# A change to a kernel

A Trainium2 kernel in Tile for eight cores. Each change is traced through the code before it is run; then its result is given, and at the end why.

## The inputs

The reference program's inputs, by name, type and shape, before any split over the cores:

~~~text
x: bfloat16 [2708, 128]
adj: bfloat16 [2708, 2708]
L0_gnn_W: bfloat16 [128, 128]
L0_gnn_b: bfloat16 [128]
L1_gnn_Wq: bfloat16 [1024, 128]
L1_gnn_Wk: bfloat16 [1024, 128]
L1_gnn_Wv: bfloat16 [1024, 128]
L1_gnn_Wo: bfloat16 [128, 1024]
L2_gnn_W_n: bfloat16 [128, 128]
L2_gnn_b_n: bfloat16 [128]
L2_gnn_W_c: bfloat16 [128, 128]
L2_gnn_b_c: bfloat16 [128]
L2_gnn_gamma: bfloat16 [128]
L2_gnn_beta: bfloat16 [128]
L3_gnn_weight: bfloat16 [128, 128]
L3_gnn_bias: bfloat16 [128]
L3_gnn_w1: bfloat16 [128, 256]
L3_gnn_b1: bfloat16 [128]
~~~

## The kernel

This version passes the check below. Parts that the changes do not touch are left out, as marked.

~~~python
from contextlib import ExitStack
import numpy as np
import concourse.bass as bass
import concourse.tile as tile
from concourse import mybir
BF = mybir.dt.bfloat16
F32 = mybir.dt.float32
AF = mybir.ActivationFunctionType
# ... lines 9 to 19 stand in the diff
GROUPS = [list(range(8))]
TAIL0 = N - 32
GRP = [7] * 16 + [8] * 2
KT = []
for _q, _n in enumerate(GRP):
    KT += [(_q, _h) for _h in range(1 if _n == 7 else 2)]
NK = len(KT)
def subset_tables():
    m = np.zeros((128, NK, 128), np.float32)
# ... lines 29 to 31 left out
    for kt, (q, h) in enumerate(KT):
        for r in range(128):
            bits = [(r >> b) & 1 for b in range(7)] + ([h] if GRP[q] == 8 else [])
            for b, v in enumerate(bits):
# ... lines 36 to 38 left out
def tw(i):
    return 128 if i < 21 else 20
def cs(k, t):
    return 677 * (k // 2) + 339 * (k % 2) + 113 * t
def cw(k, t):
    return 112 if (k % 2 == 1 and t == 2) else 113
def input_shard_spec():
    return {}
def kernel(tc, ins, outs):
    nc = tc.nc
    out = outs[0]
    x, adj = ins["x"], ins["adj"]
# ... lines 51 to 58 left out
        mt[c, 112, 3] = 1.0
    mask_d = nc.inline_tensor(mt, name="mask_c")
    m_, mc_, wn_ = subset_tables()
    bft = mybir.dt.np(BF)
    subs_d = nc.inline_tensor(m_.reshape(128, NK * 128).astype(bft), name="subs_c")
    subc_d = nc.inline_tensor(mc_.reshape(128, NK * 128).astype(bft), name="subc_c")
    wn_d = nc.inline_tensor(wn_, name="wn_c")
    tl = np.zeros((128, 16), np.float32)
# ... lines 67 to 73 stand in the diff
    pid = nc.sync.partition_id()
    half = pid & 1
    why = "the core index is below 8"
    own = nc.s_assert_within((pid >> 1) * 677 + half * 339, 0, 2370, skip_runtime_bounds_check_because=why)
    shr = nc.s_assert_within((pid >> 1) * 677 + 338, 0, 2369, skip_runtime_bounds_check_because=why)
    nc.scalar.preload_act_table_set("natural_log_exp_and_others")
    def inv_sqrt_margin(pool, tl, P, T):
        z = pool.tile([P, T], F32, name=f"ism{P}")
        nc.vector.tensor_scalar(out=z[:], in0=tl[:], scalar1=1e-18, scalar2=None, op0=OP.max)
        nc.scalar.activation(out=z[:], in_=z[:], func=AF.Ln)
        nc.scalar.activation(out=z[:], in_=z[:], func=AF.Exp, scale=0.5)
        nz = pool.tile([P, T], F32, name=f"isn{P}")
        nc.vector.tensor_scalar(out=nz[:], in0=tl[:], scalar1=0.0, scalar2=None, op0=OP.is_gt)
        nc.vector.tensor_tensor(out=z[:], in0=z[:], in1=nz[:], op=OP.mult)
        nc.vector.tensor_scalar(out=z[:], in0=z[:], scalar1=1e-8, scalar2=None, op0=OP.add)
        r = pool.tile([P, T], F32, name=f"isr{P}")
        nc.vector.reciprocal(out=r[:], in_=z[:])
        return r
    def load_own(eng, tl, src):
        eng.dma_start(out=tl[:, 0:2, :], in_=src[bass.ds(own, 226), :].rearrange("(t p) d -> p t d", p=113))
        eng.dma_start(out=tl[0:112, 2, :], in_=src[bass.ds(own + 226, 112), :])
        eng.dma_start(out=tl[112:113, 2, :], in_=src[bass.ds(shr, 1), :])
    def layernorm(pool, src, P, T, outt, eps):
        st = pool.tile([P, T, 6], F32, name="ln_st")
        mv = pool.tile([P, T, 2], F32, name="ln_mv")
        rs = pool.tile([P, T], F32, name="ln_rs")
        for t in range(T):
            nc.vector.bn_stats(out=st[:, t, :], in_=src[:, t, :])
            nc.vector.bn_aggr(out=mv[:, t, :], in_=st[:, t, :])
        nc.scalar.activation(out=rs[:], in_=mv[:, :, 1], func=AF.Ln, bias=eps[:P])
        nc.scalar.activation(out=rs[:], in_=rs[:], func=AF.Exp, scale=-0.5)
        for t in range(T):
            nc.vector.tensor_scalar(out=outt[:, t, :], in0=src[:, t, :], scalar1=mv[:, t, 0:1],
                                    scalar2=rs[:, t:t + 1], op0=OP.subtract, op1=OP.mult)
    with tc.tile_pool(name="glob", bufs=1) as G:
        identf = G.tile([128, 128], F32, name="identf")
        ident = G.tile([128, 128], BF, name="ident")
        mk = G.tile([128, 4], F32, name="mk")
        eps = G.tile([128, 1], F32, name="eps")
        x1 = G.tile([113, 3, 128], F32, name="x1")
        nc.sync.dma_start(out=identf[:], in_=ident_d[:])
# ... lines 115 to 357 stand in the diff
                nc.sync.dma_start(out=w[:], in_=ins[nm][:, :])
                wt = S.tile([128, cols // 128, 128], BF, name="wt_" + nm)
                for b in range(cols // 128):
                    ps = pool.tile([128, 128], BF, name="tw", tag="tw")
                    nc.tensor.transpose(ps[:], w[:, b * 128:(b + 1) * 128], ident[:])
                    nc.vector.tensor_copy(out=wt[:, b, :], in_=ps[:])
                return wt
            def load_col(nm):
                v = S.tile([128, 1], BF, name="v_" + nm)
                nc.sync.dma_start(out=v[:], in_=ins[nm][:].unsqueeze(1))
# ... lines 368 to 373 stand in the diff
            nc.vector.tensor_copy(out=xm[:, 0:2, :], in_=x1[:, 0:2, :])
            nc.vector.tensor_scalar(out=xm[:, 2, :], in0=x1[:, 2, :], scalar1=mk[0:113, 2:3], scalar2=None, op0=OP.mult)
            with tc.tile_pool(name="op", bufs=1) as OS, tc.tile_pool(name="opp", bufs=1, space=PSUM) as PO:
                OT = OS.tile([128, WIN * 128], BF, name="OT")
                WT = OS.tile([128, 128, 128], BF, name="WT")
                nc.vector.memset(OT[:], 0.0)
                for g in range(4):
                    lo = 4 * g * N - RG[g] * 128
                    nc.sync.dma_start(out=WT[32 * g:32 * g + 8, :, :], in_=wod[:, :, :])
                    nc.sync.dma_start(out=OT[32 * g:32 * g + 8, lo:lo + 4 * N], in_=od[:, 4 * g * N:4 * (g + 1) * N])
# ... lines 384 to 388 left out
                for s, yy in ((0, yA), (1, yB)):
                    pg = [PO.tile([128, WIN], F32, name=f"pg{g}", tag=f"pg{g}") for g in range(4)]
# ... lines 391 to 394 left out
                    for g in range(4):
                        nc.vector.tensor_tensor(out=yy[:, RG[g]:RG[g] + WIN], in0=pg[g][:], in1=yy[:, RG[g]:RG[g] + WIN], op=OP.add)
                yT = OS.tile([128, 339], F32, name="yT")
                nc.vector.scalar_tensor_tensor(out=yT[:], in0=yA[:, 0:339], scalar=mk[:, 1:2], in1=yB[:, 0:339], op0=OP.mult, op1=OP.add)
                nc.vector.scalar_tensor_tensor(out=yT[:, 0:338], in0=yA[:, 1:339], scalar=mk[:, 0:1], in1=yT[:, 0:338], op0=OP.mult, op1=OP.add)
                nc.vector.scalar_tensor_tensor(out=yT[:, 338:339], in0=yA[:, 0:1], scalar=mk[:, 0:1], in1=yT[:, 338:339], op0=OP.mult, op1=OP.add)
                for t in range(3):
                    ps = PO.tile([113, 128], F32, name="yt", tag="yt")
                    nc.tensor.transpose(ps[:], yT[:, t * 113:(t + 1) * 113], identf[:])
                    nc.vector.tensor_tensor(out=mine[0:113, t * 128:(t + 1) * 128], in0=ps[:], in1=xm[:, t, :], op=OP.add)
            def allgather(dst, src):
                with tc.collective(replica_groups=GROUPS, shared_outs=[dst[:]], sems=1) as cc:
                    (recv,) = cc.sems
                    cc.remote_dma_broadcast_einops(dst[:], src[:], remote_sem=recv, repeat="R p f -> S p R f")
                    cc.wait_inc(recv, 16, acquire=[dst[:]])
            VU = es.enter_context(tc.tile_pool(name="vu", bufs=1))
            x3s = S.tile([113, 24, 128], F32, name="x3s")
            h3 = S.tile([128, NT, 128], BF, name="h3")
            h3T = S.tile([128, NT * 128], BF, name="h3T")
            h3o = S.tile([128, 339], BF, name="h3o")
            h3d = nc.dram_tensor("h3d", [128, N], BF)
# ... lines 416 to 421 left out
            with tc.tile_pool(name="l2", bufs=1) as L, tc.tile_pool(name="l2p", bufs=2, space=PSUM) as PT:
                adjc = L.tile([113, 24, 339], BF, name="adjc")
                for k in range(8):
                    for t in range(3):
                        w = cw(k, t)
                        r0 = cs(k, t)
                        nc.sync.dma_start(out=adjc[0:w, 3 * k + t, 0:338], in_=adj[r0:r0 + w, bass.ds(own, 338)])
                        nc.sync.dma_start(out=adjc[0:w, 3 * k + t, 338:339], in_=adj[r0:r0 + w, bass.ds(shr, 1)])
# ... lines 430 to 432 left out
                h2T = L.tile([128, N], BF, name="h2T")
                x2T = L.tile([128, N], BF, name="x2T")
                hp = L.tile([128, N], F32, name="hp")
# ... lines 436 to 438 left out
                nc.vector.scalar_tensor_tensor(out=zp[96:113, :, 0, 256:384], in0=zp[96:113, :, 1, 256:384], scalar=mk[96:113, 3:4],
                                               in1=zp[96:113, :, 0, 256:384], op0=OP.mult, op1=OP.add)
                zt = zall[0:113].rearrange("p k (t f) -> p (k t) f", t=3)
                layernorm(L, zt, 113, 24, h2, eps)
                nc.vector.tensor_scalar(out=h2[:], in0=h2[:], scalar1=0.0, scalar2=None, op0=OP.max)
                agg = L.tile([113, 3, 128], BF, name="agg")
                aggT = L.tile([128, 339], BF, name="aggT")
                WnT = load_t("L2_gnn_W_n", 128, PT)
                WcT = load_t("L2_gnn_W_c", 128, PT)
                for t in range(3):
                    ps = PT.tile([113, 128], F32, name="ag", tag="mm")
                    for kt in range(24):
                        w = cw(kt // 3, kt % 3)
                        nc.tensor.matmul(ps[:], lhsT=adjc[0:w, kt, t * 113:(t + 1) * 113], rhs=h2[0:w, kt, :],
                                         start=kt == 0, stop=kt == 23)
                    nc.vector.tensor_scalar(out=agg[:, t, :], in0=ps[:], scalar1=ideg[:, t:t + 1], scalar2=None, op0=OP.mult)
                    pt = PT.tile([128, 128], BF, name="tw", tag="tw")
                    nc.tensor.transpose(pt[:, 0:113], agg[:, t, :], ident[0:113, 0:113])
# ... lines 457 to 461 left out
                for kt in range(24):
                    w, c0 = cw(kt // 3, kt % 3), cs(kt // 3, kt % 3)
                    pt = PT.tile([128, 2, 128], BF, name="t2", tag="t2")
# ... lines 465 to 474 left out
                for k in range(8):
                    w, c0 = 339 - k % 2, cs(k, 0)
# ... lines 477 to 493 left out
                for a in range(0, NT, 4):
# ... lines 495 to 499 left out
                    e_ = min(b, 21)
# ... lines 501 to 505 left out
                for a in range(0, NT, 8):
                    b = min(a + 8, NT)
                    pt = PT.tile([128, 8, 128], BF, name="t2", tag="t2")
# ... lines 509 to 514 left out
                for kt in range(24):
                    w, c0 = cw(kt // 3, kt % 3), cs(kt // 3, kt % 3)
                    pt = PT.tile([128, 128], F32, name="t3", tag="mm")
# ... lines 518 to 542 left out
            with tc.tile_pool(name="vp", bufs=2, space=PSUM) as PV:
                for kt in range(NK):
                    for hf in range(2):
                        ps = PV.tile([128, 3, 512], F32, name="vps", tag="vps")
                        for c in range(3):
                            c0 = N0[hf] + c * CH
# ... lines 549 to 563 left out
            with tc.tile_pool(name="l3", bufs=3) as L, tc.tile_pool(name="l3d", bufs=2, space=PSUM) as PD, \
                    tc.tile_pool(name="l3n", bufs=2, space=PSUM) as PN, tc.tile_pool(name="l3s", bufs=1, space=PSUM) as PS:
                sup = PS.tile([128, 339], F32, name="sup")
                for jt in range(NT):
# ... lines 568 to 570 left out
                    for qp in range(9):
# ... lines 572 to 587 left out
                        for s_ in range(2):
                            R = L.tile([128, 339], BF, name="R", tag="R")
# ... lines 590 to 615 left out
~~~

## The check

Each version is built for the chip and then run in the instruction-level simulator with its race detector on. The run must end, and the outputs must be finite and agree with the reference within bounds. A version can fail by a data race, a semaphore race, a deadlock, NaN or inf, wrong values, a read of memory that it has not written, or a refusal by the build. The simulator fills memory that was never written with NaN and refuses most reads of bytes that still belong to an earlier tile. Tile gives a tile its slot at its first write; tiles of one tag take their slots in the order in which the code first writes them, while other ready work may be reordered; a deadlock over slots is found when the kernel is built.

## Change 1, to the kernel above

~~~diff
--- before.py
+++ after.py
@@ -9,11 +9,13 @@
 OP = mybir.AluOpType
 AX = mybir.AxisListType
 PSUM = bass.MemoryType.PSUM
+RIGHT = "right"
 N, D = 2708, 128
 NT = 22
 NH = 16
 CH = 452
 HALF = 3 * CH
+NP = 2 * HALF
 N0 = [0, N - HALF]
 RG = [0, 84, 169, 253]
 WIN = 86
@@ -67,7 +69,9 @@
     tl[np.arange(128) % 32 >= 12, 8:] = 1.0
     tail_d = nc.inline_tensor(tl, name="tail_c")
     vd = nc.dram_tensor("vd", [339 * 1024], BF)
-    qd = nc.dram_tensor("qd", [8, NH * N], BF)
+    qd = nc.dram_tensor("qd", [8, NH * NP], BF)
+    dvec = nc.dram_tensor("dvec", [N], F32)
+    ajd = nc.dram_tensor("ajd", [128, NT * 339], BF)
     kd = nc.dram_tensor("kd", [8, NH * N], BF)
     od = nc.dram_tensor("od", [8, NH * N], BF)
     wod = nc.dram_tensor("wod", [8, 128, 128], BF)
@@ -115,243 +119,289 @@
         nc.sync.dma_start(out=mk[:], in_=mask_d[bass.ds(pid, 1), :, :].rearrange("a p c -> p (a c)"))
         nc.vector.memset(eps[:], 1e-5)
         nc.vector.tensor_copy(out=ident[:], in_=identf[:])
-        with tc.tile_pool(name="attn", bufs=1) as A:
-            expA = A.tile([128, 22, N], BF, name="expA")
+        PCS = [(0, 8), (8, 16), (16, 22)]
+        with ExitStack() as AS:
+            A = AS.enter_context(tc.tile_pool(name="attn", bufs=1))
+            EA = [A.tile([128, b - a, 8, 339], BF, name=f"EA{a}") for a, b in PCS]
             h1T = A.tile([128, 339], BF, name="h1T")
-            with tc.tile_pool(name="sa", bufs=1) as S, tc.tile_pool(name="sab", bufs=3) as SB, \
-                    tc.tile_pool(name="sap", bufs=2, space=PSUM) as PT, \
-                    tc.tile_pool(name="sap2", bufs=1, space=PSUM) as PA:
-                xa = S.tile([128, NT, 128], BF, name="xa")
-                nc.vector.memset(xa[:, 21, :], 0.0)
-                nc.sync.dma_start(out=xa[:, 0:21, :], in_=x[0:2688, :].rearrange("(t p) d -> p t d", p=128))
-                nc.sync.dma_start(out=xa[0:20, 21, :], in_=x[2688:2708, :])
-                xo = S.tile([113, 3, 128], BF, name="xo")
-                load_own(nc.sync, xo, x)
-                W0 = S.tile([128, 128], BF, name="W0")
-                nc.sync.dma_start(out=W0[:], in_=ins["L0_gnn_W"][:, :])
-                b0 = S.tile([1, 128], BF, name="b0")
-                nc.sync.dma_start(out=b0[:], in_=ins["L0_gnn_b"][None, :])
-                one1 = S.tile([1, 128], BF, name="one1")
-                nc.vector.memset(one1[:], 1.0)
-                dall = S.tile([128, NT], F32, name="dall")
-                down = S.tile([113, 3], F32, name="down")
-                nc.vector.memset(dall[:], 1.0)
-                adjTo = G.tile([128, NT, 339], BF, name="adjTo")
-                TCH = [(0, 8), (8, 16), (16, 21), (21, 22)]
+            dg = A.tile([113, 8, 3], F32, name="dg")
+            TS = ExitStack()
+            T = TS.enter_context(tc.tile_pool(name="prep", bufs=1, side=RIGHT, reuse_waits="tile"))
+            PP = TS.enter_context(tc.tile_pool(name="pp", bufs=1, space=PSUM))
+            XS = ExitStack()
+            S = XS.enter_context(tc.tile_pool(name="sa", bufs=1, reuse_waits="tile"))
+            bank = [PP.tile([128, 512], F32, name=f"bank{i_}") for i_ in range(5)]
+            for b_ in bank:
+                nc.vector.memset(b_[:], 0.0)
+            bi = [0]
+            def nbank():
+                bi[0] += 1
+                return bank[bi[0] % 5]
+            def tpt():
+                return PP.tile([128, 8, 128], BF, name="tp", tag="tp", bufs=3)
+            at = [S.tile([113, N], BF, name=f"at{t}") for t in range(3)]
+            for t in range(3):
+                if t < 2:
+                    nc.sync.dma_start(out=at[t][:], in_=adj[bass.ds(own + 113 * t, 113), :])
+                else:
+                    nc.sync.dma_start(out=at[t][0:112, :], in_=adj[bass.ds(own + 226, 112), :])
+                    nc.sync.dma_start(out=at[t][112:113, :], in_=adj[bass.ds(shr, 1), :])
+            xa = S.tile([128, NT, 128], BF, name="xa")
+            nc.gpsimd.memset(xa[:, 21, :], 0.0)
+            nc.scalar.dma_start(out=xa[:, 0:21, :], in_=x[0:2688, :].rearrange("(t p) d -> p t d", p=128))
+            nc.scalar.dma_start(out=xa[0:20, 21, :], in_=x[2688:2708, :])
+            W0 = S.tile([128, 128], BF, name="W0")
+            nc.scalar.dma_start(out=W0[:], in_=ins["L0_gnn_W"][:, :])
+            b0 = S.tile([1, 128], BF, name="b0")
+            nc.scalar.dma_start(out=b0[:], in_=ins["L0_gnn_b"][None, :])
+            one1 = S.tile([1, 128], BF, name="one1")
+            nc.gpsimd.memset(one1[:], 1.0)
+            xo = S.tile([113, 3, 128], BF, name="xo")
+            load_own(nc.sync, xo, x)
+            wld = []
+            for nm in ("L1_gnn_Wv", "L1_gnn_Wk", "L1_gnn_Wq"):
+                w = T.tile([128, 8, 128], BF, name="wl_" + nm)
+                nc.sync.dma_start(out=w[:, 0:4, :], in_=ins[nm][bass.ds(half * 512, 512), :].rearrange("(b p) d -> p b d", p=128))
+                nc.sync.dma_start(out=w[:, 4:8, :], in_=ins[nm][bass.ds(512 - half * 512, 512), :].rearrange("(b p) d -> p b d", p=128))
+                wld.append(w)
+            wo = T.tile([128, 1024], BF, name="wo")
+            nc.sync.dma_start(out=wo[:, 0:512], in_=ins["L1_gnn_Wo"][:, bass.ds(half * 512, 512)])
+            nc.sync.dma_start(out=wo[:, 512:1024], in_=ins["L1_gnn_Wo"][:, bass.ds(512 - half * 512, 512)])
+            zc = T.tile([8, 64], BF, name="zc")
+            nc.gpsimd.memset(zc[:], 0.0)
+            nc.sync.dma_start(out=qd[:, :].rearrange("h (v r) -> h v r", r=678)[:, :, 677:678], in_=zc[:].unsqueeze(2))
+            down = S.tile([113, 3], F32, name="down")
+            adjTo = S.tile([128, NT, 339], BF, name="adjTo")
+            eo = [S.tile([128, b - a, 339], BF, name=f"eo{a}") for a, b in PCS]
+            for t in range(3):
+                nc.vector.tensor_reduce(out=down[:, t:t + 1], in_=at[t][:], axis=AX.X, op=OP.add)
+            diso = inv_sqrt_margin(S, down, 113, 3)
+            ideg = G.tile([113, 3], F32, name="ideg")
+            nc.vector.tensor_scalar(out=ideg[:], in0=down[:], scalar1=0.0, scalar2=None, op0=OP.is_equal)
+            nc.vector.tensor_tensor(out=ideg[:], in0=ideg[:], in1=down[:], op=OP.add)
+            nc.vector.reciprocal(out=ideg[:], in_=ideg[:])
+            nc.gpsimd.memset(adjTo[:, 21, :], 0.0)
+            for pi, (a, b) in enumerate(PCS):
                 for t in range(3):
-                    at = SB.tile([128, N], BF, name="at", tag="at")
-                    if t < 2:
-                        nc.sync.dma_start(out=at[0:113, :], in_=adj[bass.ds(own + 113 * t, 113), :])
+                    cl = slice(t * 113, (t + 1) * 113)
+                    ps = tpt()
+                    for m in range(a, b):
+                        if m < 21:
+                            nc.tensor.transpose(ps[:, m - a, :113], at[t][:, m * 128:m * 128 + 128], ident[0:113, 0:113])
+                        else:
+                            for c in range(4):
+                                nc.tensor.transpose(ps[32 * c:32 * c + 32, m - a, :113], at[t][:, TAIL0:N], ident[0:113, 0:113])
+                    if b == 22:
+                        nc.tensor.transpose(ps[0:20, 6, :113], at[t][:, 2688:N], ident[0:113, 0:113])
+                    nc.scalar.activation(out=eo[pi][:, :, cl], in_=ps[:, 0:b - a, :113], func=AF.Exp, scale=2.0)
+                    e_ = min(b, 21)
+                    nc.vector.tensor_copy(out=adjTo[:, a:e_, cl], in_=ps[:, 0:e_ - a, :113])
+                    if b == 22:
+                        nc.vector.tensor_copy(out=adjTo[0:20, 21, cl], in_=ps[0:20, 6, :113])
+            with tc.collective(replica_groups=GROUPS, shared_outs=[dg[:]] + [e[:] for e in EA], sems=4) as cc:
+                cc.remote_dma_broadcast_einops(dg[:], diso[:], remote_sem=cc.sems[0], repeat="R p f -> S p R f")
+                for pi in range(3):
+                    cc.remote_dma_broadcast_einops(EA[pi][:], eo[pi][:], remote_sem=cc.sems[pi + 1], repeat="R p m c -> S p m R c")
+                cc.wait_inc(cc.sems[0], 16, acquire=[dg[:]])
+                for pi in range(3):
+                    cc.wait_inc(cc.sems[pi + 1], 16, acquire=[EA[pi][:]])
+            nc.sync.dma_start(out=ajd[:, :], in_=adjTo[:].rearrange("p m c -> p (m c)"))
+            h0T = S.tile([128, NT, 128], BF, name="h0T")
+            layernorm(S, xa, 128, NT, xa, eps)
+            for a in range(0, NT, 8):
+                b = min(a + 8, NT)
+                ps = tpt()
+                for m in range(a, b):
+                    nc.tensor.transpose(ps[:, m - a, :], xa[:, m, :], ident[:])
+                nc.vector.tensor_scalar(out=h0T[:, a:b, :], in0=ps[:, 0:b - a, :], scalar1=0.0, scalar2=None, op0=OP.max)
+            dis = S.tile([128, NT], F32, name="dis")
+            nc.gpsimd.memset(dis[:], 1.0)
+            dvv = dvec[:].rearrange("(u r) -> u r", u=4)
+            dgv = dg[:].rearrange("p (u s) t -> p u s t", s=2)
+            nc.sync.dma_start(out=dvv[:, 0:339].rearrange("u (t p) -> p u t", p=113), in_=dgv[:, :, 0, :])
+            nc.scalar.dma_start(out=dvv[:, 339:565].rearrange("u (t p) -> p u t", p=113), in_=dgv[:, :, 1, 0:2])
+            nc.sync.dma_start(out=dvv[:, 565:677].rearrange("u p -> p u"), in_=dgv[0:112, :, 1, 2])
+            nc.sync.dma_start(out=dis[:, 0:21], in_=dvec[0:2688].rearrange("(t p) -> p t", p=128))
+            nc.scalar.dma_start(out=dis[0:20, 21:22], in_=dvec[2688:2708].unsqueeze(1))
+            wT = []
+            for i_ in range(3):
+                ps = tpt()
+                for b in range(8):
+                    nc.tensor.transpose(ps[:, b, :], wld[i_][:, b, :], ident[:])
+                w = T.tile([128, 1024], BF, name=f"wT{i_}")
+                nc.scalar.copy(out=w[:].rearrange("p (b c) -> p b c", b=8), in_=ps[:])
+                wT.append(w)
+            fcs = xa
+            for a in range(0, NT, 4):
+                b = min(a + 4, NT)
+                ps = nbank()[:].rearrange("p (a c) -> p a c", c=128)
+                for m in range(a, b):
+                    nc.tensor.matmul(ps[:, m - a, :], lhsT=h0T[:, m, :], rhs=W0[:], start=True, stop=False)
+                    nc.tensor.matmul(ps[:, m - a, :], lhsT=one1[:, :], rhs=b0[:], start=False, stop=True)
+                nc.vector.tensor_tensor(out=fcs[:, a:b, :], in0=ps[:, 0:b - a, :],
+                                        in1=dis[:, a:b].unsqueeze(2).to_broadcast([128, b - a, 128]), op=OP.mult)
+            for t in range(3):
+                ps = nbank()
+                for m in range(NT):
+                    mw = tw(m)
+                    nc.tensor.matmul(ps[:113, 0:128], lhsT=adjTo[:mw, m, t * 113:(t + 1) * 113], rhs=fcs[:mw, m, :],
+                                     start=m == 0, stop=m == NT - 1)
+                nc.vector.scalar_tensor_tensor(out=x1[:, t, :], in0=ps[:113, 0:128], scalar=diso[:, t:t + 1], in1=xo[:, t, :],
+                                               op0=OP.mult, op1=OP.add)
+            h1 = S.tile([113, 3, 128], BF, name="h1")
+            layernorm(T, x1, 113, 3, h1, eps)
+            ps = tpt()
+            for t in range(3):
+                nc.tensor.transpose(ps[:, t, 0:113], h1[:, t, :], ident[0:113, 0:113])
+            nc.vector.tensor_scalar(out=h1T[:].rearrange("p (t c) -> p t c", t=3), in0=ps[:, 0:3, 0:113],
+                                    scalar1=0.0, scalar2=None, op0=OP.max)
+            hA = T.tile([128, 339], BF, name="hA")
+            hB = T.tile([128, 339], BF, name="hB")
+            nc.gpsimd.memset(hB[:], 0.0)
+            nc.vector.tensor_scalar(out=hA[:], in0=h1T[:], scalar1=mk[:, 1:2], scalar2=None, op0=OP.mult)
+            nc.vector.scalar_tensor_tensor(out=hA[:, 1:339], in0=h1T[:, 0:338], scalar=mk[:, 0:1], in1=hA[:, 1:339],
+                                           op0=OP.mult, op1=OP.add)
+            nc.vector.scalar_tensor_tensor(out=hA[:, 0:1], in0=h1T[:, 338:339], scalar=mk[:, 0:1], in1=hA[:, 0:1],
+                                           op0=OP.mult, op1=OP.add)
+            nc.vector.tensor_copy(out=hB[:, 0:338], in_=h1T[:, 0:338])
+            hX = [hA, hB]
+            vn = T.tile([113, 3, 1024], BF, name="vn")
+            for t in range(3):
+                for s in range(2):
+                    ps = nbank()
+                    nc.tensor.matmul(ps[:113, :], lhsT=hX[s][:, t * 113:(t + 1) * 113], rhs=wT[0][:, s * 512:(s + 1) * 512],
+                                     start=True, stop=True)
+                    if s:
+                        nc.scalar.copy(out=vn[:, t, s * 512:(s + 1) * 512], in_=ps[:113, :])
                     else:
-                        nc.sync.dma_start(out=at[0:112, :], in_=adj[bass.ds(own + 226, 112), :])
-                        nc.sync.dma_start(out=at[112:113, :], in_=adj[bass.ds(shr, 1), :])
-                    nc.vector.tensor_reduce(out=down[:, t:t + 1], in_=at[0:113, :], axis=AX.X, op=OP.add)
-                    for a, b in TCH:
-                        ps = PT.tile([128, 8, 128], BF, name="tp", tag="tp")
-                        mw = tw(a)
-                        for m in range(a, b):
-                            nc.tensor.transpose(ps[:mw, m - a, :113], at[0:113, m * 128:m * 128 + mw], ident[0:113, 0:113])
-                        nc.vector.tensor_copy(out=adjTo[:mw, a:b, t * 113:(t + 1) * 113], in_=ps[:mw, 0:b - a, :113])
-                for i in range(NT):
-                    nw = tw(i)
-                    at = SB.tile([128, N], BF, name="at", tag="at")
-                    nc.sync.dma_start(out=at[:nw, :], in_=adj[i * 128:i * 128 + nw, :])
-                    nc.vector.tensor_reduce(out=dall[:nw, i:i + 1], in_=at[:nw, :], axis=AX.X, op=OP.add)
-                    for a, b in ((0, 8), (8, 16), (16, 22)):
-                        ps = PT.tile([128, 8, 128], BF, name="tp", tag="tp")
-                        for m in range(a, b):
-                            if m < 21:
-                                nc.tensor.transpose(ps[:, m - a, :nw], at[:nw, m * 128:m * 128 + 128], ident[:nw, :nw])
-                            else:
-                                for c in range(4):
-                                    nc.tensor.transpose(ps[32 * c:32 * c + 32, m - a, :nw], at[:nw, TAIL0:N], ident[:nw, :nw])
-                        nc.scalar.activation(out=expA[:, a:b, i * 128:i * 128 + nw], in_=ps[:, 0:b - a, :nw],
-                                             func=AF.Exp, scale=2.0)
-                h0 = S.tile([128, NT, 128], BF, name="h0")
-                layernorm(S, xa, 128, NT, h0, eps)
-                h0T = S.tile([128, NT, 128], BF, name="h0T")
-                for a in range(0, NT, 8):
-                    b = min(a + 8, NT)
-                    ps = PT.tile([128, 8, 128], BF, name="tp", tag="tp")
-                    for m in range(a, b):
-                        nc.tensor.transpose(ps[:, m - a, :], h0[:, m, :], ident[:])
-                    nc.vector.tensor_scalar(out=h0T[:, a:b, :], in0=ps[:, 0:b - a, :], scalar1=0.0, scalar2=None, op0=OP.max)
-                dis = inv_sqrt_margin(S, dall, 128, NT)
-                diso = inv_sqrt_margin(S, down, 113, 3)
-                ideg = G.tile([113, 3], F32, name="ideg")
-                nc.vector.tensor_scalar(out=ideg[:], in0=down[:], scalar1=0.0, scalar2=None, op0=OP.is_equal)
-                nc.vector.tensor_tensor(out=ideg[:], in0=ideg[:], in1=down[:], op=OP.add)
-                nc.vector.reciprocal(out=ideg[:], in_=ideg[:])
-                fcs = S.tile([128, NT, 128], BF, name="fcs")
-                for a in range(0, NT, 4):
-                    b = min(a + 4, NT)
-                    ps = PT.tile([128, 4, 128], F32, name="fc", tag="fc")
-                    for m in range(a, b):
-                        nc.tensor.matmul(ps[:, m - a, :], lhsT=h0T[:, m, :], rhs=W0[:], start=True, stop=False)
-                        nc.tensor.matmul(ps[:, m - a, :], lhsT=one1[:, :], rhs=b0[:], start=False, stop=True)
-                    nc.vector.tensor_tensor(out=fcs[:, a:b, :], in0=ps[:, 0:b - a, :],
-                                            in1=dis[:, a:b].unsqueeze(2).to_broadcast([128, b - a, 128]), op=OP.mult)
-                for t in range(3):
-                    ps = PA.tile([113, 128], F32, name="l0", tag="l0")
-                    for m in range(NT):
-                        mw = tw(m)
-                        nc.tensor.matmul(ps[:], lhsT=adjTo[:mw, m, t * 113:(t + 1) * 113], rhs=fcs[:mw, m, :],
-                                         start=m == 0, stop=m == NT - 1)
-                    nc.vector.scalar_tensor_tensor(out=x1[:, t, :], in0=ps[:], scalar=diso[:, t:t + 1], in1=xo[:, t, :],
-                                                   op0=OP.mult, op1=OP.add)
-                h1 = S.tile([113, 3, 128], BF, name="h1")
-                layernorm(S, x1, 113, 3, h1, eps)
-                ps = PT.tile([128, 8, 128], BF, name="tp", tag="tp")
-                for t in range(3):
-                    nc.tensor.transpose(ps[:, t, 0:113], h1[:, t, :], ident[0:113, 0:113])
-                nc.vector.tensor_scalar(out=h1T[:].rearrange("p (t c) -> p t c", t=3), in0=ps[:, 0:3, 0:113],
-                                        scalar1=0.0, scalar2=None, op0=OP.max)
-            with tc.tile_pool(name="qkv", bufs=1) as Q:
-                va = Q.tile([128, NH, 21, 16], BF, name="va")
-                vt = Q.tile([128, 4, 16], BF, name="vt")
-                kts = Q.tile([128, 4, 4, 32], BF, name="kts")
-                ks = [Q.tile([128, N], BF, name=f"ks{a}") for a in range(4)]
-                with tc.tile_pool(name="pq", bufs=1) as S, tc.tile_pool(name="pqp", bufs=2, space=PSUM) as PQ:
-                    hA = S.tile([128, 339], BF, name="hA")
-                    hB = S.tile([128, 339], BF, name="hB")
-                    nc.vector.tensor_scalar(out=hA[:], in0=h1T[:], scalar1=mk[:, 1:2], scalar2=None, op0=OP.mult)
-                    nc.vector.scalar_tensor_tensor(out=hA[:, 1:339], in0=h1T[:, 0:338], scalar=mk[:, 0:1], in1=hA[:, 1:339],
-                                                   op0=OP.mult, op1=OP.add)
-                    nc.vector.scalar_tensor_tensor(out=hA[:, 0:1], in0=h1T[:, 338:339], scalar=mk[:, 0:1], in1=hA[:, 0:1],
-                                                   op0=OP.mult, op1=OP.add)
-                    nc.vector.memset(hB[:], 0.0)
-                    nc.vector.tensor_copy(out=hB[:, 0:338], in_=h1T[:, 0:338])
-                    hX = [hA, hB]
-                    def load_w(nm):
-                        w = S.tile([128, 8, 128], BF, name="wld", tag="wld")
-                        nc.sync.dma_start(out=w[:, 0:4, :], in_=ins[nm][bass.ds(half * 512, 512), :].rearrange("(b p) d -> p b d", p=128))
-                        nc.sync.dma_start(out=w[:, 4:8, :], in_=ins[nm][bass.ds(512 - half * 512, 512), :].rearrange("(b p) d -> p b d", p=128))
-                        ps = PQ.tile([128, 8, 128], BF, name="tq", tag="tq")
-                        for b in range(8):
-                            nc.tensor.transpose(ps[:, b, :], w[:, b, :], ident[:])
-                        return ps
-                    ps = load_w("L1_gnn_Wv")
-                    wv = S.tile([128, 1024], BF, name="wv", tag="wv")
-                    nc.vector.tensor_copy(out=wv[:].rearrange("p (b c) -> p b c", b=8), in_=ps[:])
-                    vn = S.tile([113, 3, 1024], BF, name="vn")
-                    for t in range(3):
-                        for s in range(2):
-                            ps = PQ.tile([128, 512], F32, name="qp", tag="qp")
-                            nc.tensor.matmul(ps[:113, :], lhsT=hX[s][:, t * 113:(t + 1) * 113], rhs=wv[:, s * 512:(s + 1) * 512],
+                        nc.vector.tensor_copy(out=vn[:, t, s * 512:(s + 1) * 512], in_=ps[:113, :])
+            nc.sync.dma_start(out=vd[:].rearrange("(t p c) -> p t c", t=3, p=113), in_=vn[:])
+            for i_, wp in ((0, wT[1]), (1, wT[2])):
+                dst = T.tile([128, WIN * 128], BF, name="qk", tag="qk")
+                dv = dst[:].rearrange("p (r c) -> p c r", c=128)
+                for i, c0 in enumerate(range(0, 128, 5)):
+                    n = min(5, 128 - c0)
+                    ps = nbank()
+                    for c in range(c0, c0 + n):
+                        for g in range(4):
+                            nc.tensor.matmul(ps[32 * g:32 * g + 8, (c - c0) * WIN:(c - c0 + 1) * WIN],
+                                             lhsT=wp[:, c * 8:c * 8 + 8], rhs=hX[c // 64][:, RG[g]:RG[g] + WIN],
                                              start=True, stop=True)
-                            nc.scalar.copy(out=vn[:, t, s * 512:(s + 1) * 512], in_=ps[:113, :])
-                    nc.sync.dma_start(out=vd[:].rearrange("(t p c) -> p t c", t=3, p=113), in_=vn[:])
-                    nc.gpsimd.memset(va[:], 1.0)
-                    nc.gpsimd.memset(kts[:], 0.0)
+                    src = ps[:, 0:n * WIN].rearrange("p (c r) -> p c r", r=WIN)
+                    if i % 2:
+                        nc.scalar.copy(out=dv[:, c0:c0 + n, :], in_=src)
+                    else:
+                        nc.vector.tensor_copy(out=dv[:, c0:c0 + n, :], in_=src)
+                for g in range(4):
+                    lo = 4 * g * N - RG[g] * 128
+                    eng = nc.sync if g % 2 else nc.scalar
+                    if i_ == 0:
+                        eng.dma_start(out=kd[:, 4 * g * N:4 * (g + 1) * N], in_=dst[32 * g:32 * g + 8, lo:lo + 4 * N])
+                    else:
+                        eng.dma_start(out=qd[:, 4 * g * NP:4 * (g + 1) * NP].rearrange("h (v r) -> h v r", r=678)[:, :, 0:677],
+                                      in_=dst[32 * g:32 * g + 8, lo:lo + 4 * N].rearrange("h (v r) -> h v r", r=677))
+            XS.close()
+            Q = AS.enter_context(tc.tile_pool(name="qkv", bufs=1, reuse_waits="tile"))
+            va = Q.tile([128, NH, 21, 16], BF, name="va")
+            vt = Q.tile([128, 4, 16], BF, name="vt")
+            kts = Q.tile([128, 4, 4, 32], BF, name="kts")
+            ks = [Q.tile([128, N], BF, name=f"ks{a}") for a in range(4)]
+            qss = [Q.tile([96, NP], BF, name=f"qs{i_}") for i_ in range(2)]
+            tlf = Q.tile([128, 16], F32, name="tlf")
+            nc.vector.memset(kts[:], 0.0)
+            nc.vector.memset(ks[0][:], 0.0)
+            nc.gpsimd.memset(va[:, 0:4], 1.0)
+            nc.gpsimd.memset(va[:, 4:16], 1.0)
+            for a in range(1, 4):
+                nc.gpsimd.memset(ks[a][:], 0.0)
+            nc.sync.dma_start(out=tlf[:], in_=tail_d[:, :])
+            nc.vector.tensor_copy(out=vt[:], in_=tlf[:].unsqueeze(1).to_broadcast([128, 4, 16]))
+            def load_qs(b):
+                for c in range(3):
+                    nc.sync.dma_start(out=qss[b % 2][32 * c:32 * c + 32, :],
+                                      in_=qd[:, 4 * b * NP:4 * (b + 1) * NP].rearrange("h (a n) -> a h n", a=4))
+            def load_ks(b, a):
+                o = (4 * b + a) * N
+                for c in range(3):
+                    nc.sync.dma_start(out=ks[a][32 * c + 8 * a:32 * c + 8 * a + 8, :], in_=kd[:, o:o + N])
+            def load_va(hh):
+                o = hh * N * 8
+                nc.sync.dma_start(out=va[:, hh, :, 0:8], in_=vd[o:o + 21504].rearrange("(m p h) -> p m h", p=128, h=8))
+            load_ks(0, 0)
+            load_qs(0)
+            load_va(0)
+            for a in range(4):
+                for c in range(3):
+                    nc.sync.dma_start(out=kts[32 * c + 8 * a:32 * c + 8 * a + 8, :, a, :],
+                                      in_=kd[:, :].rearrange("h (b a n) -> a h b n", b=4, a=4)[a, :, :, TAIL0:N])
+                nc.sync.dma_start(out=vt[32 * a + 12:32 * a + 32, :, 0:8],
+                                  in_=vd[0:NH * N * 8].rearrange("(b a z) -> a b z", b=4, a=4)[a, :, 21504:21664].rearrange("b (p h) -> p b h", h=8))
+            for hh in range(1, NH):
+                load_va(hh)
+            for b in range(16):
+                ps = tpt()
+                for c in range(8):
+                    cc_ = b * 8 + c
+                    nc.tensor.transpose(ps[0:8, c, :], wo[:, cc_ * 8:cc_ * 8 + 8], ident[:])
+                wob = T.tile([8, 8, 128], BF, name="wob", tag="wob", bufs=2)
+                nc.vector.tensor_copy(out=wob[:], in_=ps[0:8, :, :])
+                nc.sync.dma_start(out=wod[:, b * 8:(b + 1) * 8, :], in_=wob[:])
+            TS.close()
+            with tc.tile_pool(name="pe", bufs=4, side=RIGHT) as EP, tc.tile_pool(name="po", bufs=2, side=RIGHT) as OPL, \
+                    tc.tile_pool(name="ps", bufs=2, space=PSUM) as PS, tc.tile_pool(name="pacc", bufs=1, space=PSUM) as PC:
+                accs = []
+                for i in range(2):
+                    a_ = PC.tile([128, 339], F32, name=f"acc{i}")
+                    nc.vector.memset(a_[:], 1.0)
+                    accs.append(a_)
+                it = 0
+                def score(lhs, b, hf, m, pool, tag, a2s):
+                    qs = qss[b % 2]
+                    ps = PS.tile([128, 3, 512], F32, name="sc", tag="sc")
+                    for c in range(3):
+                        n0 = HALF * hf + c * CH
+                        if a2s:
+                            for a2 in range(4):
+                                nc.tensor.matmul(ps[32 * a2:32 * a2 + 32, c, 0:CH], lhsT=kts[32 * c:32 * c + 32, b, a2, :],
+                                                 rhs=qs[32 * c:32 * c + 32, n0:n0 + CH], start=True, stop=True)
+                        else:
+                            nc.tensor.matmul(ps[:, c, 0:CH], lhsT=lhs[32 * c:32 * c + 32, m * 128:m * 128 + 128],
+                                             rhs=qs[32 * c:32 * c + 32, n0:n0 + CH], start=True, stop=True)
+                    e = pool.tile([128, HALF], BF, name="e", tag=tag)
+                    nc.scalar.activation(out=e[:].rearrange("p (c n) -> p c n", c=3), in_=ps[:, :, 0:CH],
+                                         func=AF.Exp, scale=128 ** -0.5)
+                    nc.vector.tensor_tensor(out=e[:], in0=e[:],
+                                            in1=EA[m // 8][:, m % 8, 4 * hf:4 * hf + 4, :].rearrange("p k c -> p (k c)"), op=OP.mult)
+                    return e
+                for b in range(4):
+                    if b:
+                        load_qs(b)
+                    pts = [None, None]
                     for a in range(4):
-                        nc.gpsimd.memset(ks[a][:], 0.0)
-                    tlf = S.tile([128, 16], F32, name="tlf")
-                    nc.sync.dma_start(out=tlf[:], in_=tail_d[:, :])
-                    nc.vector.tensor_copy(out=vt[:], in_=tlf[:].unsqueeze(1).to_broadcast([128, 4, 16]))
-                    for hh in range(NH):
-                        o = hh * N * 8
-                        nc.sync.dma_start(out=va[:, hh, :, 0:8], in_=vd[o:o + 21504].rearrange("(m p h) -> p m h", p=128, h=8))
-                        p0 = 32 * (hh % 4) + 12
-                        nc.sync.dma_start(out=vt[p0:p0 + 20, hh // 4, 0:8], in_=vd[o + 21504:o + 21664].rearrange("(p h) -> p h", h=8))
-                    for nm, dd in (("L1_gnn_Wq", qd), ("L1_gnn_Wk", kd)):
-                        ps = load_w(nm)
-                        wp = S.tile([128, 128, 32], BF, name="wp", tag="wp")
-                        nc.gpsimd.memset(wp[:], 0.0)
-                        nc.vector.tensor_copy(out=wp[:, :, 0:8], in_=ps[:].rearrange("p b (c h) -> p (b c) h", h=8))
-                        dst = S.tile([128, WIN * 128], BF, name="qk", tag="qk")
-                        dv = dst[:].rearrange("p (r c) -> p c r", c=128)
-                        for i, c0 in enumerate(range(0, 128, 5)):
-                            n = min(5, 128 - c0)
-                            ps = PQ.tile([128, 512], F32, name="qp", tag="qp")
-                            for c in range(c0, c0 + n):
-                                for g in range(4):
-                                    nc.tensor.matmul(ps[32 * g:32 * g + 32, (c - c0) * WIN:(c - c0 + 1) * WIN],
-                                                     lhsT=wp[:, c, :], rhs=hX[c // 64][:, RG[g]:RG[g] + WIN],
-                                                     start=True, stop=True)
-                            src = ps[:, 0:n * WIN].rearrange("p (c r) -> p c r", r=WIN)
-                            if i % 2:
-                                nc.scalar.copy(out=dv[:, c0:c0 + n, :], in_=src)
-                            else:
-                                nc.vector.tensor_copy(out=dv[:, c0:c0 + n, :], in_=src)
-                        for g in range(4):
-                            lo = 4 * g * N - RG[g] * 128
-                            nc.sync.dma_start(out=dd[:, 4 * g * N:4 * (g + 1) * N], in_=dst[32 * g:32 * g + 8, lo:lo + 4 * N])
-                    for b in range(4):
-                        for a in range(4):
-                            for c in range(3):
-                                o = (4 * b + a) * N
-                                nc.sync.dma_start(out=kts[32 * c + 8 * a:32 * c + 8 * a + 8, b, a, :], in_=kd[:, o + TAIL0:o + N])
-                    wo = S.tile([128, 1024], BF, name="wo", tag="wld")
-                    nc.sync.dma_start(out=wo[:, 0:512], in_=ins["L1_gnn_Wo"][:, bass.ds(half * 512, 512)])
-                    nc.sync.dma_start(out=wo[:, 512:1024], in_=ins["L1_gnn_Wo"][:, bass.ds(512 - half * 512, 512)])
-                    for b in range(16):
-                        ps = PQ.tile([128, 8, 128], BF, name="tq", tag="tq")
-                        for c in range(8):
-                            cc = b * 8 + c
-                            nc.tensor.transpose(ps[0:8, c, :], wo[:, cc * 8:cc * 8 + 8], ident[:])
-                        wob = S.tile([8, 8, 128], BF, name="wob", tag="wv")
-                        nc.vector.tensor_copy(out=wob[:], in_=ps[0:8, :, :])
-                        nc.sync.dma_start(out=wod[:, b * 8:(b + 1) * 8, :], in_=wob[:])
-                with tc.tile_pool(name="pe", bufs=4) as EP, tc.tile_pool(name="po", bufs=2) as OPL, \
-                        tc.tile_pool(name="ps", bufs=2, space=PSUM) as PS, tc.tile_pool(name="pacc", bufs=1, space=PSUM) as PC:
-                    accs = []
-                    for i in range(2):
-                        a_ = PC.tile([128, 339], F32, name=f"acc{i}")
-                        nc.vector.memset(a_[:], 1.0)
-                        accs.append(a_)
-                    it = 0
-                    for b in range(4):
-                        qs = OPL.tile([128, N], BF, name="qs", tag="qs")
-                        for c in range(3):
-                            nc.sync.dma_start(out=qs[32 * c:32 * c + 32, :],
-                                              in_=qd[:, 4 * b * N:4 * (b + 1) * N].rearrange("h (a n) -> a h n", a=4))
-                        pts = []
-                        for a in range(4):
-                            o = (4 * b + a) * N
-                            for c in range(3):
-                                nc.sync.dma_start(out=ks[a][32 * c + 8 * a:32 * c + 8 * a + 8, :], in_=kd[:, o:o + N])
+                        if b or a:
+                            load_ks(b, a)
+                        hh = 4 * b + a
+                        for hf in range(2):
+                            acc = accs[it % 2]
+                            it += 1
+                            for m in range(21):
+                                e = score(ks[a], b, hf, m, EP, "e", False)
+                                for j in range(4):
+                                    nc.tensor.matmul(acc[32 * j:32 * j + 16, :], lhsT=va[:, hh, m, :],
+                                                     rhs=e[:, 339 * j:339 * j + 339], start=m == 0, stop=False)
                             if a == 0:
-                                for hf in range(2):
-                                    ps = PS.tile([128, 3, 512], F32, name="sc", tag="sc")
-                                    for c in range(3):
-                                        for a2 in range(4):
-                                            n0 = N0[hf] + c * CH
-                                            nc.tensor.matmul(ps[32 * a2:32 * a2 + 32, c, 0:CH], lhsT=kts[32 * c:32 * c + 32, b, a2, :],
-                                                             rhs=qs[32 * c:32 * c + 32, n0:n0 + CH], start=True, stop=True)
-                                    pt = OPL.tile([128, HALF], BF, name="pt", tag=f"pt{hf}")
-                                    nc.scalar.activation(out=pt[:].rearrange("p (c n) -> p c n", c=3), in_=ps[:, :, 0:CH],
-                                                         func=AF.Exp, scale=128 ** -0.5)
-                                    nc.vector.tensor_tensor(out=pt[:], in0=pt[:], in1=expA[:, 21, N0[hf]:N0[hf] + HALF], op=OP.mult)
-                                    pts.append(pt)
-                            hh = 4 * b + a
-                            for hf in range(2):
-                                acc = accs[it % 2]
-                                it += 1
-                                for m in range(21):
-                                    ps = PS.tile([128, 3, 512], F32, name="sc", tag="sc")
-                                    for c in range(3):
-                                        n0 = N0[hf] + c * CH
-                                        nc.tensor.matmul(ps[:, c, 0:CH], lhsT=ks[a][32 * c:32 * c + 32, m * 128:m * 128 + 128],
-                                                         rhs=qs[32 * c:32 * c + 32, n0:n0 + CH], start=True, stop=True)
-                                    e = EP.tile([128, HALF], BF, name="e", tag="e")
-                                    nc.scalar.activation(out=e[:].rearrange("p (c n) -> p c n", c=3), in_=ps[:, :, 0:CH],
-                                                         func=AF.Exp, scale=128 ** -0.5)
-                                    nc.vector.tensor_tensor(out=e[:], in0=e[:], in1=expA[:, m, N0[hf]:N0[hf] + HALF], op=OP.mult)
-                                    for j in range(4):
-                                        nc.tensor.matmul(acc[32 * j:32 * j + 16, :], lhsT=va[:, hh, m, :],
-                                                         rhs=e[:, 339 * j:339 * j + 339], start=m == 0, stop=False)
-                                for j in range(4):
-                                    nc.tensor.matmul(acc[32 * j:32 * j + 16, :], lhsT=vt[32 * a:32 * a + 32, b, :],
-                                                     rhs=pts[hf][32 * a:32 * a + 32, 339 * j:339 * j + 339], start=False, stop=True)
-                                rec = OPL.tile([128, 339], F32, name="rec", tag="rec")
-                                nc.vector.reciprocal(out=rec[:], in_=acc[:])
-                                nc.vector.stream_shuffle(out=rec[:], in_=rec[:], mask=[8] * 32)
-                                on = OPL.tile([128, 339], BF, name="on", tag="on")
-                                nc.vector.tensor_tensor(out=on[:], in0=acc[:], in1=rec[:], op=OP.mult)
-                                for j in range(4):
-                                    sk = 4 if (hf == 1 and j == 0) else 0
-                                    o = hh * N + N0[hf] + 339 * j + sk
-                                    nc.sync.dma_start(out=od[:, o:o + 339 - sk], in_=on[32 * j:32 * j + 8, sk:339])
+                                pts[hf] = score(None, b, hf, 21, OPL, f"pt{hf}", True)
+                            for j in range(4):
+                                nc.tensor.matmul(acc[32 * j:32 * j + 16, :], lhsT=vt[32 * a:32 * a + 32, b, :],
+                                                 rhs=pts[hf][32 * a:32 * a + 32, 339 * j:339 * j + 339], start=False, stop=True)
+                            rec = OPL.tile([128, 339], F32, name="rec", tag="rec")
+                            nc.vector.reciprocal(out=rec[:], in_=acc[:])
+                            nc.vector.stream_shuffle(out=rec[:], in_=rec[:], mask=[8] * 32)
+                            on = OPL.tile([128, 339], BF, name="on", tag="on")
+                            nc.vector.tensor_tensor(out=on[:], in0=acc[:], in1=rec[:], op=OP.mult)
+                            for j in range(4):
+                                o = hh * N + cs(4 * hf + j, 0)
+                                nc.sync.dma_start(out=od[:, o:o + 339 - j % 2], in_=on[32 * j:32 * j + 8, 0:339 - j % 2])
         with tc.tile_pool(name="post", bufs=1) as S, ExitStack() as es:
             def load_t(nm, cols, pool, eng=nc.scalar):
                 w = S.tile([128, cols], BF, name="w_" + nm)
@@ -368,6 +418,8 @@
                 vf = S.tile([128, 1], F32, name="f_" + nm)
                 nc.vector.tensor_copy(out=vf[:], in_=v[:])
                 return vf
+            adjTo = S.tile([128, NT, 339], BF, name="adjTo")
+            nc.sync.dma_start(out=adjTo[:].rearrange("p m c -> p (m c)"), in_=ajd[:, :])
             mine = S.tile([128, 384], BF, name="mine")
             nc.gpsimd.memset(mine[:], 0.0)
             xm = S.tile([113, 3, 128], F32, name="xm")
~~~

### Trace

1. Hunks in order.
- Constants: `RIGHT`, `NP = 2*HALF = 2712`.
- DRAM: `qd` grows to `[8, NH*NP]`; `dvec` and `ajd` are new.
- Attention preparation: `expA` is replaced by three gathered tiles `EA` plus `dg`. Pools `prep` (right side), `sa` and `pp` are opened by `ExitStack`. PSUM is five `bank` tiles plus tag `tp` with 3 buffers. A collective with 4 semaphores replaces the full adjacency load.
- Q/K/V: weights and projections move into `prep`. `XS.close()` comes before `qkv`, and `TS.close()` before the score loop.
- Score loop: q columns are padded to 2712, and outputs are cut by `339 - j % 2`.
- `post`: `adjTo` is reloaded from `ajd`.

2. Padded q. `NP` is 4 × 678 per head, and 16 heads give 64 runs of 678, which matches `zc` `[8, 64]`. The q stores fill 0:677 of each run, and `zc` fills element 677. Each group holds 4N = 10832 = 16 × 677 elements. So `load_qs` reads only bytes that were written, all of them through `qd`, which Tile tracks.

3. Does the gathered column order match q? Core k owns rows from `677*(k//2)+339*(k%2)`. Column 338 is row `shr`, which on an odd core repeats base+338. In `EA`, core 2v+1 column 338 is flat column 678v+677, exactly the zero pad of q. With `HALF = 1356 = 4*339`, the slice `4*hf:4*hf+4` matches `n0 = HALF*hf + c*CH`. Outputs go to `cs(4*hf+j, 0)` with 338 columns when j is odd, so the duplicate is never stored. Values agree.

4. Transposes. For piece (16, 22), slots 0 to 4 hold m = 16..20 and slot 5 holds the four 32-partition copies of the tail. Slot 6 holds `ps[0:20, 6, :113]`. `Exp` reads slots 0:6, all 128 partitions written. `adjTo` copies slots 0:5, then 20 partitions of slot 6, and row block 21 was memset. An odd output of 113 elements zeroes the half-word after it at most, element 113, which no reader takes. This reads nothing unwritten.

5. PSUM. Five F32 banks of 2 KiB plus three `tp` tiles of 8 × 128 × 2 = 2048 bytes make 8 banks. After `TS.close()`, the score pool takes 2 × 3 banks and the accumulators 2, again 8. The q/k copies read partitions 8..31 of each quadrant, which the 8-column matmuls leave alone. `nc.vector.memset(b_[:], 0.0)` on persistent tiles makes those bytes written and finite.

6. Degrees. `dvv[:, 0:339]`, `[339:565]` and `[565:677]` cover each run of 677, so `dvec` is written over 2708 elements before the `dis` loads. `dis` row 21 beyond partition 20 is 1.0 from the memset. `fcs` aliases `xa`, whose last readers are the transposes into `h0T`. Those precede the matmuls that feed the `fcs` writes, so the data flow orders them.

7. Collective. One semaphore serves each broadcast, each waited with `wait_inc(..., 16, acquire=...)`, the same count as the printed `allgather`. No semaphore is shared by two broadcasts, so no increment of one can satisfy another's wait.

8. SBUF space: preparation now holds `A`, `prep` and `sa` together. Bytes per partition:
- `glob`: 512 + 256 + 16 + 4 + 1536 + 12 (`ideg`) = 2336.
- `attn`: `EA` 22 × 8 × 339 × 2 = 119328; `h1T` 678; `dg` 96. Sum 120102.
- `sa`: `at` 3 × 5416 = 16248; `xa` 5632; `W0`, `b0`, `one1` 768; `xo` 768; `down` 12; `adjTo` 14916; `eo` 14916; margin tiles 36; `h0T` 5632; layernorm 528 + 176 + 88 = 792; `dis` 88; `h1` 768. Sum 60576.
- `prep`: `wl_*` 6144; `wo` 2048; `zc` 128; `wT*` 6144; layernorm 108; `hA`, `hB` 1356; `vn` 6144; `qk` 86 × 128 × 2 = 22016; `wob` 2 × 2048 = 4096. Sum 48184.
Total: 2336 + 120102 + 60576 + 48184 = 231198.

9. Against the limit. The Trainium skill's SBUF page gives 224 KiB = 229376 bytes per partition on trn2, about 208 KiB = 212992 after the descriptor scratch. The total is 18206 over the usable size and over the whole SRAM too. Partial partition counts (113, 8) save nothing, as a tile reserves its bytes on all 128.

10. Could some of it be non-concurrent? `wob` is first written after `XS.close()`. Leaving it out gives 227102, still 14110 over 212992. `qk` and `vn` are written before `XS.close()`, while `sa` is open. The tiles have distinct names, hence slots of their own; only `qk` and `wob` share a tag among their own uses. Whether `reuse_waits="tile"` frees dead tiles inside an open pool is not shown. It reads as a setting for taking over a closed pool's bytes.

11. Cross-check with the earlier version. Its tightest point was `glob` 17252 (with `adjTo`), `attn` 119830, `qkv` 33568 and `pq` 41868, in all 212518. That lies 474 bytes under 212992, and there `wo` borrowed tag `wld` and `wob` tag `wv`. The passing code agrees with a 208 KiB budget summed over tags.

12. Second phase: after `XS.close()`, `qkv` is `va` 10752 + `vt` 128 + `kts` 1024 + `ks` 21664 + `qss` 10848 + `tlf` 64 = 44480. With `glob`, `attn` and `prep` that is 215102, also 2110 over. The score loop itself, 2336 + 120102 + 44480 + 10848 + 14916 = 192682, fits.

13. Remaining places. `score` uses `kts` partitions 0:96 only, and those are zeroed and loaded. `ks` reloads write after earlier reads, which Tile orders. `ajd` is stored from `adjTo` before `post` reads it back, tracked through the DRAM tensor.

14. Weighing. The dataflow, padding, PSUM banks and semaphores trace clean. The space sum is the one fault, met at the build before anything runs, in two phases. The remaining doubt is whether tile space is handed back inside an open pool. The forecast is that the build will refuse the kernel for lack of SBUF.

Verdict before the run: the build refuses it (chance of passing: 33 in 100).

### Result

The version was refused by the build.

~~~text
ValueError: Not enough space for pool "sa" with 59.4375 kb per partition, max_allocated=0 in MemoryType.SB. There was 41.03125 kb per partition left
Pool allocated at kernel.py:157
~~~

## Trying a fix

Steps 8 to 10 found it: pool "sa" needs 59.4375 kb (60864 bytes) but 41.03125 kb (42016) are left, 18848 short. Tag `qk`, 22016 bytes in `prep`, is first written after the last use of "sa"; a successor pool there also cures step 12's excess.

~~~diff
--- before.py
+++ after.py
@@ -277,6 +277,8 @@
                         nc.vector.tensor_copy(out=vn[:, t, s * 512:(s + 1) * 512], in_=ps[:113, :])
             nc.sync.dma_start(out=vd[:].rearrange("(t p c) -> p t c", t=3, p=113), in_=vn[:])
+            XS.close()
+            K = XS.enter_context(tc.tile_pool(name="qkp", bufs=1, reuse_waits="tile"))
             for i_, wp in ((0, wT[1]), (1, wT[2])):
-                dst = T.tile([128, WIN * 128], BF, name="qk", tag="qk")
+                dst = K.tile([128, WIN * 128], BF, name="qk", tag="qk")
                 dv = dst[:].rearrange("p (r c) -> p c r", c=128)
                 for i, c0 in enumerate(range(0, 128, 5)):
~~~

Space left beside `prep` rises to 64032 bytes. Pool `sa` takes 60864, then `qkp` 22016, then `qkv` 44608 with padding, so each fits. The emptied `XS` accepts the new pool, and its later close frees it before `qkv`. The projections read only `wT`, `hA` and `hB`, which stay in `prep`. A fault in the untried collective or scattered DMAs may still show, but the traced dataflow makes a pass likelier. Chance of passing: 75 in 100.

The patched version was refused by the build.

~~~text
ValueError: Unable to balance aps with more than 3 dims for APs dvec and dg_116 with shapes [113, 4, 2, 1] and [113, 4, 2, 1]; aps [[1, 113], [677, 4], [113, 2], [1, 1]] and [[24, 113], [6, 4], [1, 2], [1, 1]]
Generated at kernel.py:222
ant_traceback:   File "test.py", line 546, in test_kernel
_ret = kernel(tc, ins, outs)
File "kernel.py", line 222, in kernel
nc.scalar.dma_start(out=dvv[:, 339:565].rearrange("u (t p) -> p u t", p=113), in_=dgv[:, :, 1, 0:2])
I-418: ACT DMACopy wait:S[DMAHW7_88]>=32 wait:S[DMAHOSTGEN1_88]>=16 wait:S[collective_0_88]>=16 out=[sym_ap(dvec)] in=[sym_ap(dg_116)] queue=qActDynamicHW mode=Copy oob_is_err=True cce_op=AluOpType.bypass single_packet=False ant_dge_precooked=False  update:S[DMAHW7_88]+=16 layer=timed_kernel
~~~

### A second try, on top of the first

The first fault is gone: pool "sa" is no longer refused, and a fault that it hid now shows. Line 222 copies `dgv[:, :, 1, 0:2]` into `dvv[:, 339:565]`. Partition, u and t have counts 113, 4, 2; the `dvec` steps 1, 677, 113 and the `dg` steps 24, 6, 1 let no two merge. As the innermost `dvec` step is 113, a unit dim [1, 1] follows: four dims, where three are the limit. Change 1 brought the line. The store into `dvv[:, 0:339]` above it has counts 113, 4, 3 and needs four likewise. The third store fixes t, so [112, 4, 1] stays at three. A repair can fix t in the other two as well: one DMA per block of 113, to the same addresses. The first `dis` load and the `zc` store also have three dims.

~~~diff
--- before.py
+++ after.py
@@ -219,6 +219,8 @@
             dvv = dvec[:].rearrange("(u r) -> u r", u=4)
             dgv = dg[:].rearrange("p (u s) t -> p u s t", s=2)
-            nc.sync.dma_start(out=dvv[:, 0:339].rearrange("u (t p) -> p u t", p=113), in_=dgv[:, :, 0, :])
-            nc.scalar.dma_start(out=dvv[:, 339:565].rearrange("u (t p) -> p u t", p=113), in_=dgv[:, :, 1, 0:2])
+            for t in range(3):
+                nc.sync.dma_start(out=dvv[:, 113 * t:113 * t + 113].rearrange("u p -> p u"), in_=dgv[:, :, 0, t])
+            for t in range(2):
+                nc.scalar.dma_start(out=dvv[:, 339 + 113 * t:452 + 113 * t].rearrange("u p -> p u"), in_=dgv[:, :, 1, t])
             nc.sync.dma_start(out=dvv[:, 565:677].rearrange("u p -> p u"), in_=dgv[0:112, :, 1, 2])
             nc.sync.dma_start(out=dis[:, 0:21], in_=dvec[0:2688].rearrange("(t p) -> p t", p=128))
~~~

Each new store has shape [113, 4] plus the unit dim, three in all, in the same form as the store of `dvv[:, 565:677]`. The blocks 0, 113, 226, 339 and 452, with 565:677, still cover 677 elements per run, so `dis` reads only written bytes. No space is added. The other rearranged DMAs count at most three dims. What stays untried is the run itself, the four-semaphore collective above all, so some doubt remains. Chance of passing: 70 in 100.

The patched version passed the check.

The pass confirms the split by t and that pool `qkp` fits; the patched version was not run on a chip. Both faults are cured: five stores write the addresses of two, and `qk` leaves `prep`. The cost is an added order: `qk` waits for the `sa` tiles whose bytes it takes. The store into `dvv[:, 0:339]` needed the same mending by its counts, but no run refused it by itself.

## Why change 1 failed

Two rules decide it, both shown by the build's messages. First, an SBUF pool is charged every tag in full, its `bufs` slots at the size of the largest tile, each padded to 32 bytes per partition, beside all the SBUF pools still open. So padded, glob, attn and prep take 170816; with what was left that makes 212832, which is 160 bytes under the 208 KiB of the Trainium skill's SBUF page. The printed code does not explain that gap. Before the change the preparation and projection pools were opened in separate `with` blocks and never stood together.

Second, a DMA's two access patterns must balance to at most three dims each, and here the stepped innermost dim of `dvec` costs an extra dim of count 1. A store that regroups partition, u and t at once is past that. Before the change each core reduced every degree itself into `dall`, so no degree went through DRAM and no such store existed.

On a chip. The build refuses this version, so no program exists and nothing reaches a chip.

The trace in hindsight. The forecast was right. Steps 8 and 9 decided it, with the right pools and cause.

False numbers, since 32-byte padding was left out and, in steps 9 to 12, the limit was taken 160 bytes too high:
- Step 8: "Total: 2336 + 120102 + 60576 + 48184 = 231198" is 2400 + 120128 + 60864 + 48288 = 231680.
- Step 9: "18206 over the usable size"; the message gives 18848.
- Step 10: "227102" without `wob` is 227584, and "14110" is 14752 against the limit of 212832.
- Step 11: "474 bytes under 212992"; the earlier kernel's padded sum is 212800, 32 under 212832.
- Step 12: "44480" for `qkv` is 44608, "215102" is 215424, and "2110 over" is 2592. The score loop's "192682" is 193056, which still fits. The overflow after `XS.close()` is real on paper, not run; in the patched version the sum there is 193408.

Step 10 left open whether `reuse_waits="tile"` shares bytes inside an open pool. The message settles it: `sa` was charged every tile in full.

Step 14: "The space sum is the one fault" is false. Step 6 checked which elements of `dvec` the stores cover, but not how many dims each store needs, and the build refused one of them once the space was mended.

To carry over. When a change opens long-lived pools through `ExitStack`, add up each SBUF pool over its tags, with every slot padded to 32 bytes, at each point where pools overlap, and check whether tiles used only late share a pool's lifetime with tiles already dead. For each new rearranged DMA, merge the dims of each side, count the dims that each side has once the two are balanced, with one more where the innermost dim is stepped, as here in `dvec`, and hold each count to three.
